# A change to a kernel

A Trainium2 kernel in raw Bass. Each change is traced through the code before it is run; then its result is given, and at the end why.

## The inputs

From the reference program:

~~~python
kernel_name = 'mk_audio_tower_d1_tok_audfeat1024_r4_bd32a4'
~~~

The reference program's inputs, by name, type and shape:

~~~text
x: float32 [16, 375, 256]
L0_tok_W: float32 [512, 256]
L0_tok_b: float32 [256]
L0_ffn_sim_matrix: float32 [256, 8]
L0_ffn_gates: float32 [8]
L0_ffn_q_proj: float32 [8, 256, 128]
L0_ffn_k_proj: float32 [8, 256, 128]
L0_ffn_v_proj: float32 [8, 256, 128]
L0_ffn_o_proj: float32 [8, 128, 256]
~~~

## The kernel

This version passes the check below. Parts that the changes do not touch are left out, as marked.

~~~python
import math
from contextlib import ExitStack
import concourse.bass as bass
from concourse import mybir
P = 128
ALU = mybir.AluOpType
ACT = mybir.ActivationFunctionType
F32 = mybir.dt.float32
F16 = mybir.dt.float16
AX_X = mybir.AxisListType.X
X_SCALE = 2.0 ** 6
LN_SCALE = 2.0 ** 11
W_SCALE = 2.0 ** 8
R_SCALE = 2.0 ** 4
Q_SCALE = 2.0 ** 4
P_SCALE = 2.0 ** 13
# ... lines 17 to 20 left out
def audio_tower_kernel(nc, x, tok_w, tok_b, sim_matrix, gates, q_proj, k_proj, v_proj, o_proj, out):
    B, T1, C = x.shape
    T = T1 - 1
    E, _, D = q_proj.shape
    NT = -(-T // P)
    TP = NT * P
    LAST = T - (NT - 1) * P
    NC = C // P
    PAIRS = NT * E // 2
    KEYS = [min((i + 1) * P, T) for i in range(NT)]
    S_OFF = [P * i * (i + 1) // 2 for i in range(NT)]
    PT_OFF = [sum(TP - P * jj for jj in range(j)) for j in range(NT)]
    PW = S_OFF[-1] + TP
    SCORE_SCALE = 1.0 / (Q_SCALE * Q_SCALE * math.sqrt(D))
    LOG_P = math.log(P_SCALE)
    with ExitStack() as ctx:
        def sb(name, shape, dt=F32):
            return ctx.enter_context(nc.sbuf_tensor(name, shape, dt))
        def sem(name):
            return ctx.enter_context(nc.semaphore(name))
        h = sb("h", [P, B, NT, C])
        w_qkv = sb("w_qkv", [P, 2, 3, NC, E, D], F16)
        w_o = sb("w_o", [P, 2, E * C], F16)
        w_tok = sb("w_tok", [P, 2, NC, C], F16)
        w_sim = sb("w_sim", [P, NC, 2, E], F16)
        ident = sb("ident", [P, P])
        ident16 = sb("ident16", [P, P], F16)
        causal = sb("causal", [P, TP])
# ... lines 49 to 54 left out
        region_a = sb("region_a", [P, 3 * NT * TP + PW])
        region_b = sb("region_b", [P, 4 * NT * C])
        region_c = sb("region_c", [P, 2 * NT * C + E * C])
        def part(region, start, *dims):
            flat = region[:, start:start + math.prod(dims)]
            names = "abcd"[:len(dims)]
            sizes = {k: n for k, n in zip(names[1:], dims[1:])}
            return flat.rearrange(f"p ({' '.join(names)}) -> p {' '.join(names)}", **sizes)
        xin = part(region_c, 0, 2, NT, C)
        xinT = sb("xinT", [P, 2, 2, NC, TP], F16)
# ... lines 65 to 67 left out
        xs = [part(region_b, n * NT * C, NT, C) for n in (0, 1)]
        xhl = [sb(f"xhl{n}", [P, 2, NT, C + 2 * (2 - n)], F16) for n in (1, 2)]
        sum_column = sb("sum_column", [P, NT])
        xT = [sb(f"xT{n}", [P, 2, NC, TP], F16) for n in (1, 2)]
        rnorm_row = sb("rnorm_row", [P, TP])
        inv_norms = part(region_a, 0, NT, TP)
        cosine = part(region_a, NT * TP, NT, T)
        exp1 = part(region_a, 2 * NT * TP, NT, T)
        exp1_hl = sb("exp1_hl", [P, 2, NT, TP], F16)
        inv_sum1 = sb("inv_sum1", [P, NT])
        hx_scaled = part(region_b, 2 * NT * C, NT, C)
        hx = part(region_b, 3 * NT * C, NT, C)
        last_sum = part(region_b, 3 * NT * C, 2, C)
# ... lines 81 to 84 left out
        mask16 = sb("mask16", [P, NT, P], F16)
        maskT = sb("maskT", [E, TP], F16)
        mask_all = sb("mask_all", [P, E, TP], F16)
        route_w = sb("route_w", [P, B, NT, E])
        xm = sb("xm", [P, E, 2 * NC, TP], F16)
        qT = sb("qT", [P, 2, TP], F16)
        kT = sb("kT", [P, 2, TP], F16)
        vT = sb("vT", [P, 2, TP], F16)
        v_tok = sb("v_tok", [P, 2, NT, D], F16)
        scores = region_a[:, 3 * NT * TP:3 * NT * TP + PW]
        row_max = sb("row_max", [P, NT])
        neg_max = sb("neg_max", [P, NT])
        exp2 = sb("exp2", [P, PW])
        exp2_hl = sb("exp2_hl", [P, 2, PW], F16)
        sum2 = sb("sum2", [P, NT])
        sum2_scaled = sb("sum2_scaled", [P, NT])
# ... lines 101 to 107 stand in the diff
        stage_qkv = stage.rearrange("p (m c e d) -> p m c e d", m=3, c=NC, e=E)
        w_qkv_hi, w_qkv_lo = (w_qkv[:, k, :, :, :, :].rearrange("p m c e d -> p (m c e d)") for k in range(2))
        def qkv_pieces(flat):
            return flat.rearrange("p (n w) -> p n w", n=3 * NC)
        stage_o = part(region_c, 2 * NT * C, 2, E * C // 2)
        stage_tok = part(region_b, E * C, 2, NC, C)
        stage_sim = sb("stage_sim", [P, 4, NC, E])
        sim_norm = sb("sim_norm", [P, 4, E])
        gate_tmp = sb("gate_tmp", [P, 3, E])
        RR = 32 + B
        read_x = region_b[0:B, E * C // 2:E * C // 2 + C]
        read_bias = region_b[0:RR, E * C // 2 + C:E * C // 2 + 2 * C]
        read_row = region_b[0:RR, E * C // 2 + 2 * C:E * C // 2 + 3 * C]
        read_xT = sb("read_xT", [P, NC, RR])
        read_hl = sb("read_hl", [P, C], F16)
        pick32 = sb("pick32", [P, B])
        pick = sb("pick", [P, B, 1], F16)
        d_rnorm = nc.dram_tensor("d_rnorm", [B, TP], F32, kind="Internal").ap()
        d_mask = nc.dram_tensor("d_mask", [B, E * TP], F16, kind="Internal").ap()
        bank = [ctx.enter_context(nc.psum_tensor(f"bank{i}", [P, 512], F32)) for i in range(8)]
        qkv_bank = [bank[0], bank[1], bank[5]]
        out_bank = [bank[2], bank[3]]
        work = [bank[4], bank[5]]
        turn = [bank[6], bank[7]]
        att_bank = [bank[5], bank[4], bank[7]]
        last_bank = [bank[4], bank[6], bank[7]]
        def as16(b, n):
            return b[:, 0:n // 2].bitcast(F16)
# ... lines 136 to 232 left out
        s_pv_done = sem("pv_done")
        s_ao_hi = sem("ao_hi")
        s_ao_lo = sem("ao_lo")
# ... lines 236 to 238 left out
        s_pair_done = sem("pair_done")
        s_pair_added = sem("pair_added")
        s_pair_scaled = sem("pair_scaled")
        s_tile_summed = sem("tile_summed")
# ... lines 243 to 261 left out
            with loop_engine.Fori(3, B - 1) as i:
                step(i, i + 1, i, i - 1, i - 2)
            step(B - 1, None, B - 1, B - 2, B - 3)
            step(B, None, None, B - 1, B - 2)
            step(B + 1, None, None, None, B - 1)
        RP = 8
        def early(m):
            return isinstance(m, int) and m == 0
        def second(m):
            return isinstance(m, int) and m == 1
        def final(b):
            return isinstance(b, int) and b == B - 1
# ... lines 274 to 280 stand in the diff
        @block.sync
        def _(sp):
            def load(b, par, waits):
                if waits:
                    sp.wait_ge(s_in_turned, (b - 1) * NC).then_inc(s_sp_passed, 1)
                load_whole_tiles(b, par)
                load_rest(b, par)
            def load_whole_tiles(b, par):
                sem_in = s_x_loaded1 if par else s_x_loaded0
                sp.dma_start(xin[:, par, 0:NT - 1, :],
                             x[b, 1:1 + (NT - 1) * P, :].rearrange("(t p) c -> p t c", p=P)).then_inc(sem_in, 16)
            def load_rest(b, par):
# ... lines 293 to 299 left out
            def norms_in(g):
                sp.wait_ge(s_rn_stored, 16 * (g + 1)).then_inc(s_sp_passed, 1)
                if later(g):
                    sp.wait_ge(s_invn_ready, NT * g).then_inc(s_sp_passed, 1)
                sp.dma_start(rnorm_row[:, :], d_rnorm[g, :].partition_broadcast(P)).then_inc(s_rn_loaded, 16)
            def mask_around(f):
# ... lines 306 to 308 left out
                if later(f):
                    sp.wait_ge(s_xm_ready, E * f).then_inc(s_sp_passed, 1)
                for k in range(2):
                    sp.dma_start(mask_all[:, k * (E // 2):(k + 1) * (E // 2), :].rearrange("p e t -> p (e t)"),
                                 d_mask[f, k * (E // 2) * TP:(k + 1) * (E // 2) * TP].partition_broadcast(P)).then_inc(
# ... lines 314 to 337 left out
            def store(n, t):
                if final(n) and t == NT - 1:
# ... lines 340 to 358 left out
        def _(pool):
# ... lines 360 to 379 left out
            for b in (qT, kT, vT, aoT):
# ... lines 381 to 386 left out
            g.affine_select(out=causal[:, TP - P:TP], in_=causal[:, TP - P:TP], compare_op=ALU.is_ge, fill=MASKED,
# ... lines 388 to 391 left out
            g.tensor_copy(xhl[0][:, 0, :, C:C + 1], sum_column[:, :].unsqueeze(2))
# ... lines 393 to 397 left out
            def norm_rows(n, b, scale, floor):
                sm, v, chain = small[n], moments[n][:, :, 1], (s_pool1, s_pool2)[n]
                per = 5
                pool.wait_ge((s_moments1, s_moments2)[n], NT * (b + 1)).then_inc(s_pool_passed, 1)
                g.tensor_scalar(sm[:, 0, :], v, LN_EPS, None, ALU.add).then_inc(chain, 1)
                pool.wait_ge(chain, per * b + 1).then_inc(s_pool_passed, 1)
                g.tensor_tensor(sm[:, 1, :], sm[:, 0, :], m_half[:, :], ALU.pow).then_inc(chain, 1)
                pool.wait_ge(chain, per * b + 2).then_inc(s_pool_passed, 1)
                g.tensor_scalar(sm[:, 4, :], sm[:, 1, :], LN_SCALE, None, ALU.mult).then_inc((s_scale1, s_scale2)[n], 1)
                g.tensor_tensor(sm[:, 2, :], v, sm[:, 1, :], ALU.mult).then_inc(chain, 1)
                pool.wait_ge(chain, per * b + 3).then_inc(s_pool_passed, 1)
                g.tensor_tensor(sm[:, 3, :], sm[:, 2, :], sm[:, 1, :], ALU.mult).then_inc(chain, 1)
                pool.wait_ge(chain, per * b + 4).then_inc(s_pool_passed, 1)
                g.tensor_scalar(sm[:, 2, :], sm[:, 3, :], C * scale, floor * scale, ALU.mult, ALU.max).then_inc(chain, 1)
                pool.wait_ge(chain, per * b + 5).then_inc(s_pool_passed, 1)
                if n == 0 and later(b):
# ... lines 414 to 416 left out
            def low_1(b):
                pool.wait_ge(s_hi1, b + 1).then_inc(s_pool_passed, 1)
                if later(b):
                    pool.wait_ge(s_att_done, NT * b).then_inc(s_pool_passed, 1)
                g.tensor_tensor(xhl[0][:, 1, :, 0:C], xs[0][:, :, :], xhl[0][:, 0, :, 0:C],
                                ALU.subtract).then_inc(s_lo1, 1)
            def route_weights(b):
                at = [0]
                per = 6
                def after(ins):
                    ins.then_inc(s_weigh_pool, 1)
                    at[0] += 1
                    pool.wait_ge(s_weigh_pool, per * b + at[0]).then_inc(s_pool_passed, 1)
                mask = lg[:, 8, :, :]
                pool.wait_ge(s_mask_ready, 2 * (b + 1)).then_inc(s_pool_passed, 1)
                after(g.tensor_tensor(lg[:, 9, :, :], lg[:, 4, :, :], mask, ALU.mult))
                after(g.tensor_scalar(lg[:, 7, :, :], mask, -1.0, 1e9, ALU.add, ALU.mult))
                after(g.tensor_tensor(lg[:, 9, :, :], lg[:, 9, :, :], lg[:, 7, :, :], ALU.add))
                pool.wait_ge(s_weigh_dve, 3 * b + 1).then_inc(s_pool_passed, 1)
                after(g.tensor_tensor(lg[:, 6, :, :], lg[:, 9, :, :],
                                      row3[:, 2, :].unsqueeze(2).broadcast_to([P, NT, E]), ALU.subtract))
                pool.wait_ge(s_weigh_dve, 3 * b + 3).then_inc(s_pool_passed, 1)
                after(g.tensor_tensor(lg[:, 9, :, :], lg[:, 7, :, :],
                                      row3[:, 4, :].unsqueeze(2).broadcast_to([P, NT, E]), ALU.mult))
# ... lines 441 to 447 stand in the diff
                pool.wait_ge(s_tile_summed, per * n + 2 * t + 1).then_inc(s_pool_passed, 1)
                g.tensor_tensor(prod_sum[:, 2, :], prod_sum[:, 0, :], prod_sum[:, 1, :], ALU.add).then_inc(s_tile_summed, 1)
                pool.wait_ge(s_tile_summed, per * n + 2 * t + 2).then_inc(s_pool_passed, 1)
                pool.wait_ge(s_pair_added, PAIRS * n + (t + 1) * (E // 2)).then_inc(s_pool_passed, 1)
                g.tensor_tensor(h[:, n, t, :], prod_sum[:, 2, :], h[:, n, t, :], ALU.add).then_inc(s_tile_ready, 1)
            def rest_of_residual(f):
                if later(f):
                    pool.wait_ge(s_h2_ready, NT * f).then_inc(s_pool_passed, 1)
                g.tensor_scalar(hx_scaled[:, :, :], xs[0][:, :, :], 1.0 / LN_SCALE, None, ALU.mult).then_inc(s_hx_s, 1)
                pool.wait_ge(s_hx_s, f + 1).then_inc(s_pool_passed, 1)
                g.tensor_tensor(hx[:, :, :], hx_scaled[:, :, :], h[:, f, :, :], ALU.add).then_inc(s_hx_ready, 1)
            def spread_norms(b):
                pool.wait_ge(s_rn_loaded, 16 * (b + 1)).then_inc(s_pool_passed, 1)
                if later(b):
                    pool.wait_ge(s_cos_ready, NT * b).then_inc(s_pool_passed, 1)
                for t in range(NT):
                    g.tensor_scalar(inv_norms[:, t, t * P:TP].rearrange("p (a b) -> p a b", a=NT - t),
                                    rnorm_row[:, :].rearrange("p (b a) -> p a b", a=NT)[:, t:NT, :], small[0][:, 5, t:t + 1],
                                    1.0 / COS_EPS, ALU.mult, ALU.min).then_inc(s_invn_ready, 1)
            def low_probs(n):
                if later(n):
                    pool.wait_ge(s_pT_lo_turned, n).then_inc(s_pool_passed, 1)
                for i in range(NT):
                    pool.wait_ge(s_exp2_hi, NT * n + i + 1).then_inc(s_pool_passed, 1)
                    sl = slice(S_OFF[i], S_OFF[i] + KEYS[i])
                    done = g.tensor_tensor(exp2_hl[:, 1, sl], exp2[:, sl], exp2_hl[:, 0, sl], ALU.subtract)
                done.then_inc(s_exp2_lo, 1)
            def step(i, g1, f, m, n):
                if f is not None and not early(m):
                    rest_of_residual(f)
                if n is not None and not final(n):
# ... lines 479 to 493 left out
                if n is not None:
                    add_tile(n, 1)
                    if final(m):
                        low_probs(m)
                    if not final(n):
# ... lines 499 to 511 left out
        def _(act):
# ... lines 513 to 523 left out
            a.activation(w_tok[:, 0, :, :], stage_tok[:, 0, :, :], ACT.Copy, scale=W_SCALE).then_inc(s_tokw_hi, 1)
            def split_in(b, par):
                for c in range(NC):
# ... lines 527 to 529 left out
                    a.activation(xinT[:, par, 0, c, :], bank[2 + c][:, 0:TP], ACT.Copy, scale=X_SCALE).then_inc(s_in_hi, 1)
            def gelu(b):
                act.wait_ge(s_tok_first, b + 1)
                a.activation(h[:, b, 0:NT - 1, :], bank[0][:, :].rearrange("p (t c) -> p t c", t=NT - 1), ACT.Gelu,
                             scale=1.0 / (X_SCALE * W_SCALE)).then_inc(s_h_first, 1)
                act.wait_ge(s_tok_done, b + 1)
                a.activation(h[0:LAST, b, NT - 1, :], bank[1][0:LAST, 0:C], ACT.Gelu,
                             scale=1.0 / (X_SCALE * W_SCALE)).then_inc(s_h_ready, 1)
            def slot(b, par, piece=None):
                if b is not B - 1:
                    split_in(b + 1, 1 - par)
                if piece is not None:
                    a.activation(qkv_pieces(w_qkv_hi)[:, piece, :], qkv_pieces(stage)[:, piece, :], ACT.Copy,
                                 scale=W_SCALE).then_inc(s_w_hi, 1)
                gelu(b)
            def high(n, b):
                act.wait_ge((s_xs1, s_xs2)[n], NT * (b + 1))
                if later(b):
                    act.wait_ge((s_att_done, s_turned2_hi)[n], (NT, 1)[n] * b)
                a.activation(xhl[n][:, 0, :, 0:C], xs[n][:, :, :], ACT.Copy).then_inc((s_hi1, s_hi2)[n], 1)
            def head_high(dst, src, done, count, ready, waits, scale):
                act.wait_ge(done, count)
                for q, v in waits:
                    act.wait_ge(q, v)
                a.activation(dst[:, 0, 0:T], src[:, 0:T], ACT.Copy, scale=scale).then_inc(ready, 1)
            qkv_out = 1.0 / (LN_SCALE * W_SCALE) * Q_SCALE
            def turned_rows(f):
                act.wait_ge(s_turned1_hi, f + 1)
                if later(f):
                    act.wait_ge(s_dots_done, NT * f)
                a.activation(xT[0][:, 0, :, :].rearrange("p c t -> p (c t)"), as16(turn[0], NC * TP),
                             ACT.Copy).then_inc(s_T1_hi, 1)
                act.wait_ge(s_turned1_lo, f + 1)
                a.activation(xT[0][:, 1, :, :].rearrange("p c t -> p (c t)"), as16(turn[1], NC * TP),
                             ACT.Copy).then_inc(s_T1_lo, 1)
            def exp_cosines(f):
                for t in range(NT):
                    act.wait_ge(s_cos_ready, NT * f + t + 1)
                    if t == 0 and later(f):
                        act.wait_ge(s_exp1_lo, NT * f)
                        act.wait_ge(s_att_done, NT * f)
                    a.activation(exp1[:, t, t * P:T], cosine[:, t, t * P:T], ACT.Exp, bias=log_p[:, :],
                                 scale=1.0 / (LN_SCALE * LN_SCALE))
                    a.activation(exp1_hl[:, 0, t, t * P:T], cosine[:, t, t * P:T], ACT.Exp, bias=log_p[:, :],
                                 scale=1.0 / (LN_SCALE * LN_SCALE)).then_inc(s_exp1_hi, 1)
            def turned_rows_2(f):
                act.wait_ge(s_turned2_hi, f + 1)
                if later(f):
                    act.wait_ge(s_xm_ready, E * f)
                a.activation(xT[1][:, 0, :, :].rearrange("p c t -> p (c t)"), as16(turn[0], NC * TP),
                             ACT.Copy).then_inc(s_T2_hi, 1)
            def turned_mask(f):
                act.wait_ge(s_mask_turned, f + 1)
                if later(f):
                    act.wait_ge(s_mask_stored, 16 * f)
                a.activation(maskT[:, :], as16(turn[1], TP)[0:E, :], ACT.Copy).then_inc(s_mask_row, 1)
# ... lines 586 to 588 left out
            def exp_scores(n, i):
                act.wait_ge(s_scores_out, NT * n + i + 1)
                a.activation(neg_max[:, i:i + 1], row_max[:, i:i + 1], ACT.Identity, bias=log_p[:, :],
                             scale=-SCORE_SCALE).then_inc(s_negmax_ready, 1)
                act.wait_ge(s_negmax_ready, NT * n + i + 1)
                if i == 0:
                    if later(n):
                        act.wait_ge(s_pT_lo_turned, n)
                        act.wait_ge(s_sum2_s, n)
                        act.wait_ge(s_exp2_lo, n)
                sl = slice(S_OFF[i], S_OFF[i] + KEYS[i])
                a.activation(exp2[:, sl], scores[:, sl], ACT.Exp, bias=neg_max[:, i:i + 1],
                             scale=SCORE_SCALE, accum_out=sum2[:, i:i + 1]).then_inc(s_exp2_full, 1)
                a.activation(exp2_hl[:, 0, sl], scores[:, sl], ACT.Exp, bias=neg_max[:, i:i + 1],
                             scale=SCORE_SCALE).then_inc(s_exp2_hi, 1)
            def turned_probs(n):
                act.wait_ge(s_pT_hi_turned, n + 1)
                if later(n):
# ... lines 607 to 613 stand in the diff
                        if p == 0:
# ... lines 615 to 624 stand in the diff
                if f is not None:
                    if not early(m):
                        exp_cosines(f)
                if n is not None:
                    if not final(n):
# ... lines 630 to 637 stand in the diff
                    head_high(qT, qkv_bank[0], s_q_done, m + 1, s_q_hi,
                              [(s_scores_done, NT * m)] if later(m) else [], qkv_out)
                if f is not None:
                    turned_rows_2(f)
                scale_pairs(0, 2)
                if early(m):
                    high(0, g1)
                if f is not None:
                    turned_mask(f)
                scale_pairs(2, 3)
                if f is not None:
                    route_exp(f)
                scale_pairs(3, 5)
                if g1 is not None and not early(m):
                    high(0, g1)
                scale_pairs(5, 6)
                if m is not None:
                    head_high(kT, qkv_bank[1], s_k_done, m + 1, s_k_hi,
# ... lines 656 to 669 stand in the diff
                    turned_rows(g1)
                if m is not None and not final(m):
                    high_v()
            split_in(0, 0)
            act.wait_ge(s_zeroed, 2)
            act.wait_ge(s_consts, 2)
            load_weights(0, q_proj)
            slot(0, 0)
            load_weights(1, k_proj)
            slot(1, 1)
            load_weights(2, v_proj)
            slot(2, 0)
# ... lines 682 to 690 left out
            a.activation(w_sim[:, :, 0, :], stage_sim[:, 3, :, :], ACT.Copy).then_inc(s_sim_hi, 1)
            act.wait_ge(s_small_loaded, 16 * (NC + 1))
            a.activation(gate_tmp[:, 1, :], gate_tmp[:, 0, :], ACT.Exp, scale=-1.0).then_inc(s_gate_exp, 1)
# ... lines 694 to 709 left out
            for k in range(2):
                a.activation(w_o[:, 0, k * (E * C // 2):(k + 1) * (E * C // 2)], stage_o[:, k, :], ACT.Copy,
                             scale=W_SCALE).then_inc(s_w_hi, 1)
            pipeline(act, step)
        @block.vector
        def _(dve):
# ... lines 716 to 728 left out
            for at in (0, 32):
                v.tensor_copy(read_xT[:, :, at:at + B],
                              bank[4][:, 0:NC * B].rearrange("p (c b) -> p c b", c=NC)).then_inc(s_setup_dve, 1)
# ... lines 732 to 736 left out
            v.tensor_tensor(read_row[:, :], bank[4][0:RR, 0:C], read_bias[:, :], ALU.add).then_inc(s_setup_dve, 1)
# ... lines 738 to 742 left out
            def split_low(b, par):
                for c in range(NC):
                    dve.wait_ge(s_in_hi, NC * b + c + 1)
                    v.scalar_tensor_tensor(xinT[:, par, 1, c, :], bank[2 + c][:, 0:TP], X_SCALE, xinT[:, par, 0, c, :],
# ... lines 747 to 754 left out
            def output_weights_low(k):
                sl = slice(k * (E * C // 2), (k + 1) * (E * C // 2))
# ... lines 757 to 786 left out
            def norm_apply(n, b):
                dve.wait_ge((s_scale1, s_scale2)[n], b + 1)
                if later(b):
                    dve.wait_ge((s_lo1, s_lo2)[n], b)
                if n == 0 and later(b):
                    dve.wait_ge(s_hx_ready, b).then_inc(s_dve_passed, 1)
                for t in range(NT):
                    v.tensor_scalar(xs[n][:, t, :], h[:, b, t, :], moments[n][:, t, 0:1], small[n][:, 4, t:t + 1],
                                    ALU.subtract, ALU.mult).then_inc((s_xs1, s_xs2)[n], 1)
            def head_low(dst, src, hi, count, ready, scale):
                dve.wait_ge(hi, count)
                v.scalar_tensor_tensor(dst[:, 1, 0:T], src[:, 0:T], scale, dst[:, 0, 0:T],
                                       ALU.mult, ALU.subtract).then_inc(ready, 1)
            qkv_out = 1.0 / (LN_SCALE * W_SCALE) * Q_SCALE
            def add_pair(n, p):
                t, e0 = p // (E // 2), 2 * (p % (E // 2))
# ... lines 803 to 813 stand in the diff
                add_pair(n, first + 2)
                dve.wait_ge(s_last_summed, 1)
                dve.wait_ge(s_pair_added, PAIRS * n + first + 3)
                v.tensor_tensor(h[:, n, t, :], last_sum[:, 0, :], h[:, n, t, :], ALU.add).then_inc(s_last_summed, 1)
                dve.wait_ge(s_last_summed, 2)
                add_pair(n, first + 3)
                v.tensor_tensor(last_sum[:, 1, :], p_of[:, 2, :], p_of[:, 3, :], ALU.add).then_inc(s_last_summed, 1)
                dve.wait_ge(s_last_summed, 3)
                dve.wait_ge(s_pair_added, PAIRS * (n + 1))
                v.tensor_tensor(h[:, n, t, :], last_sum[:, 1, :], h[:, n, t, :], ALU.add).then_inc(s_last_ready, 1)
            def route(b):
                at = [0]
# ... lines 826 to 829 left out
                L, M = lg[:, 2, :, :], lg[:, 3, :, :]
# ... lines 831 to 841 left out
                if later(b):
                    dve.wait_ge(s_weigh_pool, 6 * b)
                after(v.tensor_tensor(L, lg[:, 1, :, :], sig[:, :].unsqueeze(1).broadcast_to([P, NT, E]), ALU.subtract))
                v.tensor_scalar(M, L, 0.0, None, ALU.is_gt)
# ... lines 846 to 848 left out
                v.tensor_reduce(row3[:, 0, :], M, AX_X, ALU.max)
# ... lines 850 to 859 left out
                if later(b):
                    dve.wait_ge(s_mask_turned, b)
                v.tensor_tensor(mask16[:, :, 0:E], lg[:, 0, :, :], M, ALU.add).then_inc(s_mask_ready, 1)
                v.tensor_tensor(lg[:, 8, :, :], lg[:, 0, :, :], M, ALU.add).then_inc(s_mask_ready, 1)
                assert at[0] == RP
            def mask_tokens(b, e):
# ... lines 866 to 870 left out
                if later(b):
# ... lines 872 to 875 left out
            def cosines(f, t):
                dve.wait_ge(s_invn_ready, NT * f + t + 1)
                dve.wait_ge(s_dots_done, NT * f + t + 1)
                if t == 0 and later(f):
# ... lines 880 to 882 left out
            def exp_low(f, t):
                dve.wait_ge(s_exp1_hi, NT * f + t + 1)
                if t == 0 and later(f):
# ... lines 886 to 888 left out
            def exp_lower(f):
                dve.wait_ge(s_exp1_turned, f + 1)
                turned = as16(turn[1], NC * TP).rearrange("p (a w) -> p a w", a=2)
# ... lines 892 to 894 left out
            def residual(f):
                dve.wait_ge(s_hx_ready, f + 1).then_inc(s_dve_passed, 1)
                for t in range(NT):
                    rows = P if t < NT - 1 else LAST
                    dve.wait_ge(s_att_done, NT * f + t + 1)
                    v.reciprocal(inv_sum1[0:rows, t:t + 1], att_bank[t][0:rows, C:C + 1]).then_inc(s_sum1_i, 1)
                    dve.wait_ge(s_sum1_i, NT * f + t + 1)
                    v.scalar_tensor_tensor(h[0:rows, f, t, :], att_bank[t][0:rows, 0:C], inv_sum1[0:rows, t:t + 1],
# ... lines 903 to 910 left out
            def low_2(f):
                dve.wait_ge(s_hi2, f + 1)
                if later(f):
# ... lines 914 to 916 left out
            def turned_low_2(f):
                dve.wait_ge(s_turned2_lo, f + 1)
                v.tensor_copy(xT[1][:, 1, :, :].rearrange("p c t -> p (c t)"),
                              as16(turn[1], NC * TP)).then_inc(s_T2_lo, 1)
# ... lines 921 to 928 left out
            def mask_scores(n, i, src):
                dve.wait_ge(s_scores_done, NT * n + i + 1).then_inc(s_dve_passed, 1)
                if i == 0 and later(n):
                    dve.wait_ge(s_exp2_hi, NT * n).then_inc(s_dve_passed, 1)
                    dve.wait_ge(s_negmax_ready, NT * n).then_inc(s_dve_passed, 1)
                v.tensor_tensor_reduce(scores[:, S_OFF[i]:S_OFF[i] + KEYS[i]], src[:, 0:KEYS[i]],
                                       causal[:, TP - P - i * P:TP - P - i * P + KEYS[i]], 1.0, -3e38,
                                       ALU.add, ALU.max, row_max[:, i:i + 1]).then_inc(s_scores_out, 1)
            def turned_values(n):
                dve.wait_ge(s_v_turned, n + 1)
                if later(n):
                    dve.wait_ge(s_pv_done, n)
                v.tensor_copy(v_tok[:, :, :, :].rearrange("p a t d -> p (a t d)"),
                              as16(bank[4] if final(n) else turn[0], 2 * NT * D)).then_inc(s_v_tok_ready, 1)
            def turned_probs_low(n):
                dve.wait_ge(s_pT_lo_turned, n + 1)
                if final(n):
                    dve.wait_ge(s_pv_done, n)
                v.tensor_copy(pT[:, 1, :], as16(turn[0], PW)).then_inc(s_pT_lo, 1)
            def step(i, g1, f, m, n):
                def pairs(a, b):
                    if n is not None:
                        for p in range(a, b):
                            add_pair(n, p)
# ... lines 953 to 961 left out
                if n is not None:
                    for i in range(NT) if not final(n) else ():
                        if i == NT - 1:
                            F(exp_low, 2)
                            F(exp_lower)
                        mask_scores(n, i, out_bank[i % 2])
                elif f is not None and not early(m):
                    exp_low(f, 2)
                    exp_lower(f)
                if g1 is not None:
                    norm_stats(0, g1)
                if n is not None and not final(n):
                    turned_values(n)
                F(residual)
                if n is not None and not final(n):
                    turned_probs_low(n)
# ... lines 978 to 984 stand in the diff
                if n is not None:
# ... lines 986 to 995 stand in the diff
                pairs(0, 1)
                if early(m):
                    norm_apply(0, g1)
                F(route)
                if early(m):
                    output_weights_low(0)
                    output_weights_low(1)
                pairs(1, 3)
                F(weight_max)
                pairs(3, 4)
                F(weight_sum)
                if g1 is not None and not early(m):
                    norm_apply(0, g1)
                pairs(4, 6)
                if m is not None:
                    head_low(kT, qkv_bank[1], s_k_hi, m + 1, s_k_lo, qkv_out)
                if final(m):
# ... lines 1013 to 1024 stand in the diff
                    last_tile(n)
                    return
                for e in range(E):
                    if e < 6:
                        pairs(6 + e, 7 + e)
                    if f is not None:
                        mask_tokens(f, e)
                    if early(m) and e == 0:
                        head_low(vT, qkv_bank[2], s_v_hi, m + 1, s_v_lo, qkv_out)
                    if early(m) and e == 3:
                        cosines(g1, 0)
                    if early(m) and e == 4:
# ... lines 1037 to 1040 left out
                    if e == E - 2 and m is not None and not early(m):
                        head_low(vT, qkv_bank[2], s_v_hi, m + 1, s_v_lo, qkv_out)
# ... lines 1043 to 1045 left out
            v.tensor_copy(sim_norm[:, 0, :], bank[5][:, 0:E]).then_inc(s_setup_dve, 1)
# ... lines 1047 to 1092 left out
        def _(pe):
            t_ = nc.tensor
            def turn_in(b, par):
                pe.wait_ge(s_x_loaded1 if par else s_x_loaded0, 16 * LOADS * (b // 2 + 1) if isinstance(b, int)
                           else (b + (2 - par)) * (8 * LOADS))
                for c in range(NC):
                    if later(b):
                        pe.wait_ge(s_in_lo, NC * (b - 1) + c + 1)
                    for t in range(NT):
                        last = t_.transpose(bank[2 + c][:, t * P:(t + 1) * P], xin[:, par, t, c * P:(c + 1) * P], ident[:, :])
                    last.then_inc(s_in_turned, 1)
            def project(b, par):
                pe.wait_ge(s_in_lo, NC * (b + 1))
                for t in range(NT):
                    if later(b) and t == 0:
                        pe.wait_ge(s_h_first, b)
                    if later(b) and t == NT - 1:
                        pe.wait_ge(s_h_ready, b)
                    dst = bank[t // 2][:, (t % 2) * C:(t % 2 + 1) * C]
# ... lines 1112 to 1126 left out
            for c in range(NC):
                last = t_.transpose(bank[4][:, c * B:(c + 1) * B], read_x[:, c * P:(c + 1) * P], ident[0:B, 0:B])
# ... lines 1129 to 1131 left out
            for c in range(NC):
                last = t_.matmul(bank[4][0:RR, 0:C], read_xT[:, c, :], stage_tok[:, 1, c, :],
# ... lines 1134 to 1137 left out
            for c in range(NC):
                last = t_.matmul(bank[5][:, 0:E], ones[:, :], stage_sim[:, 1, c, :], start=(c == 0), stop=(c == NC - 1))
            last.then_inc(s_setup_pe, 1)
            def turn_rows(n, b, part, dst, done):
                for c in range(NC):
                    for t in range(NT):
                        last = t_.transpose(as16(dst, NC * TP)[:, c * TP + t * P:c * TP + (t + 1) * P],
                                            xhl[n][:, part, t, c * P:(c + 1) * P], ident16[:, :])
# ... lines 1146 to 1154 left out
            def split_product(dst, left, right, starts, stops, done=None):
                k = 0
                for lp, rp in ((0, 0), (0, 1), (1, 0)):
                    last = t_.matmul(dst, left[lp], right[rp], start=(starts and k == 0), stop=(stops and k == 2),
                                     skip_group_check=True)
                    k += 1
                if done is not None:
                    last.then_inc(done, 1)
            def unit(m, which, e):
# ... lines 1164 to 1166 left out
                if e == 0:
                    if which == 0 and later(m):
                        pe.wait_ge(s_q_lo, m)
                    if which == 1 and later(m):
                        pe.wait_ge(s_k_lo, m)
                    if which == 2 and later(m):
                        pe.wait_ge(s_v_lo, m)
                dst = qkv_bank[which][:, 0:T]
                for c in range(NC):
                    split_product(dst, [w_qkv[:, p, which, c, e, :] for p in range(2)],
# ... lines 1177 to 1179 left out
            def dots(f, t, m=None):
                if t == 1 and m is not None and later(m):
                    pe.wait_ge(s_v_lo, m)
                if t == 0:
                    pe.wait_ge(s_T1_hi, f + 1)
                    pe.wait_ge(s_T1_lo, f + 1)
                    if later(f):
# ... lines 1187 to 1189 left out
                for c in range(NC):
                    split_product(work[t % 2][:, t * P:T], [xT[0][:, p, c, t * P:(t + 1) * P] for p in range(2)],
                                  [xT[0][:, p, c, t * P:T] for p in range(2)], c == 0, c == NC - 1,
                                  s_dots_done if c == NC - 1 else None)
            def turn_exp(f):
                pe.wait_ge(s_exp1_lo, NT * f + NT - 1)
                k = 0
                for p in range(2):
                    for j in range(1, NT):
                        for i in range(j):
                            last = t_.transpose(as16(turn[1], NC * TP)[:, k * P:(k + 1) * P],
# ... lines 1201 to 1203 left out
            def attend(f, t):
# ... lines 1205 to 1208 left out
                for j in range(NT):
                    for k, (ep, xp, n) in enumerate(((0, 0, C + 1), (0, 1, C), (1, 0, C + 1))):
# ... lines 1211 to 1226 left out
            def turn_mask(f):
                pe.wait_ge(s_mask_ready, 2 * (f + 1))
                pe.wait_ge(s_T2_lo, f + 1)
                for t in range(NT):
                    last = t_.transpose(as16(turn[1], TP)[:, t * P:(t + 1) * P], mask16[:, t, :], ident16[:, :])
                last.then_inc(s_mask_turned, 1)
            def score(n, i):
                if i == 0:
                    pe.wait_ge(s_q_lo, n + 1)
                    pe.wait_ge(s_k_lo, n + 1)
                    if later(n):
                        pe.wait_ge(s_pair_added, PAIRS * n)
                if i == 2:
                    pe.wait_ge(s_scores_out, NT * n + 1)
                split_product(out_bank[i % 2][:, 0:KEYS[i]], [qT[:, p, i * P:(i + 1) * P] for p in range(2)],
                              [kT[:, p, 0:KEYS[i]] for p in range(2)], True, True, s_scores_done)
            def last_scores(n):
                pe.wait_ge(s_q_lo, n + 1)
                pe.wait_ge(s_k_lo, n + 1)
                for i in range(NT):
                    split_product(last_bank[i][:, 0:KEYS[i]], [qT[:, p, i * P:(i + 1) * P] for p in range(2)],
                                  [kT[:, p, 0:KEYS[i]] for p in range(2)], True, True, s_scores_done)
            def turn_v(n):
                pe.wait_ge(s_v_hi, n + 1)
                pe.wait_ge(s_v_lo, n + 1)
                for p in range(2):
                    for t in range(NT):
                        last = t_.transpose(as16(bank[4] if final(n) else turn[0], 2 * NT * D)[:, (p * NT + t) * D:(p * NT + t + 1) * D],
                                                vT[:, p, t * P:(t + 1) * P], ident16[:, :])
                last.then_inc(s_v_turned, 1)
            def turn_probs(n, f=None):
                pe.wait_ge(s_exp2_hi, NT * (n + 1))
                pe.wait_ge(s_exp2_lo, n + 1)
                if final(n):
# ... lines 1261 to 1272 left out
            def probs_v(n):
                pe.wait_ge(s_pT_hi, n + 1)
                pe.wait_ge(s_pT_lo, n + 1)
                pe.wait_ge(s_v_tok_ready, n + 1)
                for j in range(NT):
                    nq = T - j * P
                    split_product(probs_bank(n)[:, j * P:T], [v_tok[:, p, j, :] for p in range(2)],
                                  [pT[:, p, PT_OFF[j]:PT_OFF[j] + nq] for p in range(2)], j == 0, j == NT - 1,
                                  s_pv_done if j == NT - 1 else None)
            def pair(n, p):
                t, q = p // (E // 2), p % (E // 2)
                if p == 0:
                    if not later(n):
                        pe.wait_ge(s_w_lo, 3 * NC + 2)
# ... lines 1287 to 1295 stand in the diff
                    if f is not None:
                        fn(f, *a)
                def M(*us):
                    if m is not None:
                        for u in us:
                            unit(m, u // E, u % E)
# ... lines 1302 to 1307 stand in the diff
                    M(5)
                    for t in range(NT):
                        attend(f, t)
                    M(*range(6, 13))
                    pe.wait_ge(s_hi2, f + 1)
                    turn_rows(1, f, 0, turn[0], s_turned2_hi)
                    M(13)
                    pe.wait_ge(s_lo2, f + 1)
                    turn_rows(1, f, 1, turn[1], s_turned2_lo)
                    M(14)
                    logits(f)
                    M(*range(15, 19))
                    turn_mask(f)
                    M(*range(19, 22))
                    turn_first(g1)
                    M(22, 23)
                    return
                M(0)
                F(dots, 0)
                F(dots, 1, m)
                M(*(1, 2, 3) if second(m) else (1,))
                F(dots, 2)
                if not final(n):
                    N(score, 0)
                    N(score, 1)
                if not second(m):
                    M(2)
                F(turn_exp)
                if not second(m):
                    M(3)
                if not final(n):
                    N(score, 2)
                if f is not None:
                    pe.wait_ge(s_T1_hi, f + 1)
                elif n == B - 2:
                    pe.wait_ge(s_logits_out, B)
                    pe.wait_ge(s_mask_row, B)
                N(turn_v)
                M(4)
                for t in range(NT):
                    F(attend, t)
                M(5)
                if f is None:
                    M(6, 7)
                if not final(n):
                    N(turn_probs, f)
                M(8 if f is None else 6)
                N(probs_v)
                if f is not None:
                    M(7, 8)
# ... lines 1358 to 1362 left out
                M(9)
                if f is not None:
                    pe.wait_ge(s_lo2, f + 1)
                    turn_rows(1, f, 1, turn[1], s_turned2_lo)
                N(pair, 0)
                M(10)
                F(logits)
                N(pair, 1)
                M(11, 12)
                N(pair, 2)
                M(13)
                F(turn_mask)
                N(pair, 3)
                M(14)
                N(pair, 4)
# ... lines 1378 to 1392 stand in the diff
                    N(pair, 6 + k)
                if g1 is not None:
                    turn_first(g1)
                M(22, 23)
            pe.wait_ge(s_tokw_lo, 1)
            pe.wait_ge(s_setup_dve, 6)
            pe.wait_ge(s_picked, 4)
            slot(0, 0)
            slot(1, 1)
            slot(2, 0)
            looped_slots(pe, slot)
            turn_first(0)
# ... lines 1405 to 1436 left out
def kernel(**inputs):
# ... lines 1438 to 1447 left out
    B, T1, C = inputs['x'].shape
    args.append(nc.dram_tensor("out_0_dram", (B, T1 - 1, C), _mybir.dt.from_np(_np.dtype('float32')),
# ... lines 1450 to 1453 left out
~~~

## The check

Each version is built for the chip and then run in the instruction-level simulator with its race detector on. The run must end, and the outputs must be finite and agree with the reference within bounds. A version can fail by a data race, a semaphore race, a deadlock, NaN or inf, wrong values, a read of memory that it has not written, or a refusal by the build. The simulator fills memory that was never written with NaN and refuses most reads of bytes that still belong to an earlier tile. The race detector takes semaphore waits and drains, with what follows from them, as order. Queue order serves between TensorE's matmuls and transposes, except in the row-tile case below; on another engine it does not order a compute instruction's write after an earlier compute instruction's read, whatever the distance. It also counts as data races, when nothing orders them, two engines on one PSUM bank and 32-partition quadrant, reads included; two matmuls from different row tiles of one tiling mode into one bank and quadrant; and two Pool instructions in which different Q7 cores both read or both write the same 16 partitions, the cores being counted from each operand's start partition. A wait on an engine's compute instruction covers its earlier compute instructions. Most reads of SBUF or PSUM bytes last written under another tensor's name are refused, padding included.

## Change 1, to the kernel above

~~~diff
--- before.py
+++ after.py
@@ -101,7 +101,9 @@
         inv_sum2 = sb("inv_sum2", [P, NT])
         pT = sb("pT", [P, 2, PW], F16)
         aoT = sb("aoT", [P, 2, TP], F16)
+        aoT_last = region_a[:, 0:TP].bitcast(F16).rearrange("p (a t) -> p a t", a=2)
         out_w = sb("out_w", [P, NT, E])
+        out_w_last = part(region_a, TP, NT, E)
         prod = part(region_c, 0, 2, E // 2, C)
         prod_sum = part(region_c, E * C, 3, C)
         stage = xm[:, :, :, :].rearrange("p e m t -> p (e m t)")[:, 0:2 * (3 * NC * E * D)].bitcast(F32)
@@ -274,7 +276,13 @@
         def probs_bank(n):
             return qkv_bank[2] if final(n) else out_bank[1]
         def pair_bank(n, p):
-            return (out_bank + [bank[0], bank[1]])[p % 4] if final(n) else out_bank[p % 2]
+            return ([bank[0], bank[1]] + out_bank)[p % 4] if final(n) else out_bank[p % 2]
+        def heads_out(n):
+            return aoT_last if final(n) else aoT
+        def weights_out(n):
+            return out_w_last if final(n) else out_w
+        def prod_buf(n, t):
+            return (t + 1) % 2 if final(n) else t % 2
         def later(b):
             return not isinstance(b, int) or b > 0
         block = ctx.enter_context(nc.Block())
@@ -441,7 +449,7 @@
                 after(g.tensor_tensor(route_w[:, b, :, :], lg[:, 9, :, :], mask, ALU.mult))
                 assert at[0] == per
             def add_tile(n, t):
-                buf, per = t % 2, 2 * NT
+                buf, per = prod_buf(n, t), 2 * NT
                 pool.wait_ge(s_pair_scaled, PAIRS * n + (t + 1) * (E // 2)).then_inc(s_pool_passed, 1)
                 g.tensor_tensor(prod_sum[:, 0:2, :], prod[:, buf, 0:2, :], prod[:, buf, 2:4, :],
                                 ALU.add).then_inc(s_tile_summed, 1)
@@ -607,7 +615,7 @@
                     act.wait_ge(s_pv_done, n)
                 a.activation(pT[:, 0, :], as16(turn[1], PW), ACT.Copy).then_inc(s_pT_hi, 1)
             def step(i, g1, f, m, n):
-                def scale_pairs(lo, hi):
+                def scale_pairs(lo, hi, n=n):
                     for p in range(lo, hi) if n is not None else ():
                         t, q = p // (E // 2), p % (E // 2)
                         act.wait_ge(s_pair_done, PAIRS * n + p + 1)
@@ -615,10 +623,12 @@
                             act.wait_ge(s_out_w_ready, n + 1)
                         if q == 0 and t == 2:
                             act.wait_ge(s_tile_summed, 2 * NT * n + 1)
+                        elif q == 0 and final(n):
+                            act.wait_ge(s_tile_summed, 2 * NT * n - (3 if t == 0 else 1))
                         elif q == 0 and later(n):
                             act.wait_ge(s_tile_summed, 2 * NT * n - (1 if t == 0 else 3))
-                        a.activation(prod[:, t % 2, q, :], pair_bank(n, p)[:, C:2 * C], ACT.Copy,
-                                     scale=out_w[:, t, 2 * q + 1:2 * q + 2]).then_inc(s_pair_scaled, 1)
+                        a.activation(prod[:, prod_buf(n, t), q, :], pair_bank(n, p)[:, C:2 * C], ACT.Copy,
+                                     scale=weights_out(n)[:, t, 2 * q + 1:2 * q + 2]).then_inc(s_pair_scaled, 1)
                 def high_v():
                     head_high(vT, qkv_bank[2], s_v_done, E * (m + 1), s_v_hi,
                               [(s_v_turned, m)] if later(m) else [], qkv_out)
@@ -630,8 +640,10 @@
                         for i in range(NT):
                             exp_scores(n, i)
                         turned_probs(n)
-                    head_high(aoT, probs_bank(n), s_pv_done, n + 1, s_ao_hi,
-                              [(s_pair_done, PAIRS * n)] if later(n) else [], 1.0 / (P_SCALE * Q_SCALE))
+                    head_high(heads_out(n), probs_bank(n), s_pv_done, n + 1, s_ao_hi,
+                              [(s_pair_done, PAIRS * n)] if later(n) and not final(n) else [], 1.0 / (P_SCALE * Q_SCALE))
+                    if final(n):
+                        scale_pairs(10, PAIRS, n - 1)
                 if f is not None:
                     high(1, f)
                 if m is not None:
@@ -656,14 +668,12 @@
                               [(s_scores_done, NT * m)] if later(m) else [], qkv_out)
                 if final(m):
                     scale_pairs(6, 8)
-                    exp_scores(m, 0)
+                    for i in range(NT):
+                        exp_scores(m, i)
+                    high_v()
                     scale_pairs(8, 9)
-                    exp_scores(m, 1)
+                    turned_probs(m)
                     scale_pairs(9, 10)
-                    exp_scores(m, 2)
-                    high_v()
-                    turned_probs(m)
-                    scale_pairs(10, 12)
                 else:
                     scale_pairs(6, PAIRS)
                 if g1 is not None:
@@ -803,11 +813,11 @@
                 dve.wait_ge(s_pair_scaled, PAIRS * n + p + 1)
                 if e0:
                     dve.wait_ge(s_pair_added, PAIRS * n + p)
-                v.scalar_tensor_tensor(h[:, n, t, :], pair_bank(n, p)[:, 0:C], out_w[:, t, e0:e0 + 1], h[:, n, t, :],
+                v.scalar_tensor_tensor(h[:, n, t, :], pair_bank(n, p)[:, 0:C], weights_out(n)[:, t, e0:e0 + 1], h[:, n, t, :],
                                        ALU.mult, ALU.add).then_inc(s_pair_added, 1)
             def last_tile(n):
                 t, first = NT - 1, PAIRS - E // 2
-                p_of = prod[:, t % 2, :, :]
+                p_of = prod[:, prod_buf(n, t), :, :]
                 add_pair(n, first)
                 add_pair(n, first + 1)
                 v.tensor_tensor(last_sum[:, 0, :], p_of[:, 0, :], p_of[:, 1, :], ALU.add).then_inc(s_last_summed, 1)
@@ -978,7 +988,7 @@
                 if f is not None:
                     norm_apply(1, f)
                 if n is not None:
-                    head_low(aoT, probs_bank(n), s_ao_hi, n + 1, s_ao_lo, 1.0 / (P_SCALE * Q_SCALE))
+                    head_low(heads_out(n), probs_bank(n), s_ao_hi, n + 1, s_ao_lo, 1.0 / (P_SCALE * Q_SCALE))
                     v.tensor_scalar(sum2_scaled[:, :], sum2[:, :], W_SCALE / P_SCALE, None,
                                     ALU.mult).then_inc(s_sum2_s, 1)
                 F(low_2)
@@ -986,10 +996,13 @@
                     dve.wait_ge(s_sum2_s, n + 1)
                     v.reciprocal(inv_sum2[:, :], sum2_scaled[:, :]).then_inc(s_sum2_i, 1)
                     dve.wait_ge(s_sum2_i, n + 1)
-                    v.tensor_tensor(out_w[:, :, :], route_w[:, n, :, :],
+                    v.tensor_tensor(weights_out(n)[:, :, :], route_w[:, n, :, :],
                                     inv_sum2[:, :].unsqueeze(2).broadcast_to([P, NT, E]),
                                     ALU.mult).then_inc(s_out_w_ready, 1)
                     dve.wait_ge(s_out_w_ready, n + 1)
+                    if final(n):
+                        add_pair(n - 1, 10)
+                        add_pair(n - 1, 11)
                 if m is not None:
                     head_low(qT, qkv_bank[0], s_q_hi, m + 1, s_q_lo, qkv_out)
                 F(turned_low_2)
@@ -1013,12 +1026,11 @@
                     pairs(6, 8)
                     for i in range(NT):
                         mask_scores(m, i, last_bank[i])
-                    pairs(8, 10)
                     head_low(vT, qkv_bank[2], s_v_hi, m + 1, s_v_lo, qkv_out)
+                    pairs(8, 9)
                     turned_probs_low(m)
-                    pairs(10, 11)
                     turned_values(m)
-                    pairs(11, 12)
+                    pairs(9, 10)
                     return
                 if final(n):
                     pairs(6, 8)
@@ -1287,9 +1299,11 @@
                     pe.wait_ge(s_ao_hi, n + 1)
                     pe.wait_ge(s_ao_lo, n + 1)
                 ahead = 4 if final(n) else 2
+                if final(n) and p in (2, 3):
+                    pe.wait_ge(s_pair_added, PAIRS * n + p - 3)
                 if p >= ahead:
                     pe.wait_ge(s_pair_added, PAIRS * n + p - ahead + 1)
-                split_product(pair_bank(n, p)[:, :], [aoT[:, k, t * P:(t + 1) * P] for k in range(2)],
+                split_product(pair_bank(n, p)[:, :], [heads_out(n)[:, k, t * P:(t + 1) * P] for k in range(2)],
                               [w_o[:, k, 2 * q * C:(2 * q + 2) * C] for k in range(2)], True, True, s_pair_done)
             def step(i, g1, f, m, n):
                 def F(fn, *a):
@@ -1302,6 +1316,10 @@
                 def N(fn, *a):
                     if n is not None:
                         fn(n, *a)
+                if final(n):
+                    for p in range(PAIRS):
+                        pair(n, p)
+                    return
                 if early(m):
                     M(*range(5))
                     turn_exp(f)
@@ -1378,15 +1396,19 @@
                 M(15)
                 N(pair, 5)
                 if final(m):
-                    for k in range(4):
-                        M(16 + k)
-                        N(pair, 6 + k)
-                        if k == 1:
-                            last_scores(m)
-                    M(20, 21, 22, 23)
+                    M(16)
+                    pair(n, 6)
+                    M(17)
+                    pair(n, 7)
+                    last_scores(m)
+                    M(*range(18, 24))
+                    pair(n, 8)
                     turn_probs(m)
-                    N(pair, 10)
-                    N(pair, 11)
+                    turn_v(m)
+                    pair(n, 9)
+                    probs_v(m)
+                    pair(n, 10)
+                    pair(n, 11)
                     return
                 for k in range(6):
                     M(16 + k)
~~~

### Trace

1. The diff, hunk by hunk.
 - Names: `aoT_last` is fp32 columns 0..TP of `region_a` seen as fp16. `out_w_last` is the next NT*E fp32.
 - `pair_bank` for the final batch starts with banks 0, 1, then 2, 3. `heads_out`, `weights_out` and `prod_buf` choose buffers.
 - Pool `add_tile`: buffer through `prod_buf`.
 - ACT `scale_pairs`: an `n` argument, new `s_tile_summed` counts, new buffers.
 - ACT `step(B)`: head goes to `aoT_last` without the `s_pair_done` wait, then pairs 10, 11 of batch B-2.
 - ACT `final(m)`: all three `exp_scores`, `high_v`, pair 8, `turned_probs`, pair 9.
 - DVE `add_pair` and `last_tile`: new buffers.
 - DVE `step(B)`: `head_low` and `weights_out`, then pairs 10, 11 of B-2.
 - DVE `final(m)`: order of pairs 8, 9 and the turned copies.
 - PE `pair`: a wait for p = 2, 3, and left operand `heads_out`. PE `step(B)` becomes twelve pairs. PE `final(m)` gains `turn_v` and `probs_v`.

2. Shapes. `M(22, 23)` closes the 3E units, so E = 8. With NT = 3, PAIRS = 12 and TP = 384. A [P,512] bank holds two tiles of C, so C = 256. `aoT_last` takes 384 fp32, which is 768 fp16 = 2 x 384. `out_w_last` is fp32 384..408. Both lie inside `inv_norms` (0..1152), of the same tensor `region_a`, so no foreign name is read and both are in bounds.

3. Does anything still read `inv_norms` when the new values arrive? Its reader is `cosines(B-1, t)` on DVE. The ACT head waits `s_pv_done` >= B, which follows `s_v_tok_ready` and `s_pT_lo` from DVE instructions well after those cosines. `out_w_last` is written after DVE waits `s_sum2_s` >= B, itself later on DVE. Both orders hold.

4. Does the `prod` rotation collide? Batch B-2 uses buffers 0, 1, 0 and the final batch 1, 0, 1. With n = B-1, final t=0 follows tile 1 of n-1, whose first sum is count 6(n-1)+3 = 6n-3, and the line subtracts 3. Final t=1 follows tile 2 of n-1, count 6n-1, and the line subtracts 1. Final t=2 waits 6n+1, the first sum of t=0. All match.

5. Do the banks collide? Pairs 10 and 11 of B-2 use banks 2 and 3. Final p=2 waits `PAIRS*n - 1`, when pair 10 is added; p=3 waits `PAIRS*n`, when pair 11 is added. Each add also waited for `s_pair_scaled`, so ACT's read is covered. Final p=0 and 1 use banks 0 and 1, last read by the q and k heads; `s_ao_hi` and `s_ao_lo` are later on ACT and DVE. For p >= 4, `s_pair_added` >= 12n+p-3 covers pair p-4. Closed.

6. Is there a cycle in `step(B-1)`?
 - PE issues pairs 6 and 7, `last_scores` and units 18..23, then pair 8 (needs 7 added), `turn_probs`, `turn_v` and pair 9 (needs 8 added).
 - DVE gives 8 adds before `mask_scores`.
 - ACT does its exponentials, then `high_v` after unit 23. PE reaches that unit before pair 8.
 - `low_probs(m)` on Pool follows `add_tile(n, 1)`, which needs pairs up to 7.
 - `turn_v` needs `s_v_lo`, which DVE gives before pair 8. `probs_v` needs the turned copies, issued before DVE's pair 9.
 - Pair 10 needs 9 adds and pair 11 needs 10, both from `pairs(8, 9)` and `pairs(9, 10)`.

7. `step(B)`: ACT's head waits `s_pv_done` >= B, and PE issued `probs_v` before pair 10. ACT then scales 10 and 11 while DVE reaches its adds after `out_w_last`, which waits only for the head and `sum2`. The adds for n-1 select `out_w`, not the new view. No cycle appears. The Pool line for tile 2 of B-2 is left out.

8. Do `turn_v` and `probs_v` collide in banks 4 and 5? Bank 4 held score tile 0, read by `mask_scores` before the DVE low v head; `turn_v` waits `s_v_lo`. Bank 5 held v, read by `high_v` and `head_low`, and the same wait covers both. Closed.

9. Who writes every byte of `aoT_last` that PE reads? `head_high` writes `dst[:, 0, 0:T]` and `head_low` writes `dst[:, 1, 0:T]`. PE reads `heads_out(n)[:, k, t * P:(t + 1) * P]`. At t = 2 that is columns 256..383, so T..383 are read as well. `residual` uses `LAST` rows on the last tile, and `KEYS` takes a min with T, which point to T < TP. The setup loop `for b in (qT, kT, vT, aoT):` lists `aoT` but not the new view; its body is left out. No added line clears the tail of `aoT_last`.

10. What lies in the tail? `spread_norms(B-1)` at t=0 writes `inv_norms[:, 0, 0:384]` in fp32, so the bytes are written, under the same name. For k=0, fp16 columns T..383 overlay fp32 columns T/2..191. They hold products of two real tokens' inverse norms. With random low mantissa bits, the low half of such an fp32 read as fp16 would have all five exponent bits set about once in 32. With such bits, a tail column of low halves, which has 128 partitions, would be free of inf or NaN with chance (31/32)^128, near 2%. Many columns would be affected.

11. Where does it go? A column of the stationary operand gives one output partition, so non-finite tail values would reach only rows LAST..127 of final pairs 8..11. Valid rows stay clean. ACT reads `pair_bank(n, p)[:, C:2 * C]` on all 128 rows into `prod`. DVE adds all rows into `h[:, n, t, :]`. The old `aoT` is in the setup loop. The store lines are left out; they presumably send only LAST rows, so the outputs may stay finite while NaN arises inside the run.

12. Weighing. Waits, bank turns and buffer rotation close. The remaining doubt is the uncleared tail of `aoT_last`: raw fp32 inverse norms read as fp16 by pair 8 of the final batch, which would produce inf or NaN when T < TP if their low mantissa bits are random. The forecast is a non-finite value on the way; if only the stored rows counted, the version would pass.

Verdict before the run: it produces NaN or inf (chance of passing: 30 in 100).

### Result

The version passed the check. It also gave the right result on a Trainium2 chip.

## Why change 1 passed

A near version failed with a data race:

~~~text
PsumBankConflict: PSUM bank conflict (core 0): Activation READ(bank5) and the earlier PE WRITE(bank5) both use PSUM bank 5, partitions 0-31, and nothing orders them: the earlier instruction is PE instruction #5311 and engine Activation is only synchronized with PE instructions through #5292.
Prior Instruction I-5238 :  PE Matmult out=[dt.float32@bank5_set+256:[[512, 128], [1, 118]]] in=[dt.float16@pT_set+640:[[1536, 128], [1, 118]], dt.float16@v_tok_set+256:[[768, 128], [1, 128]]] start_tensor_calc=False stop_tensor_calc=False tile_size=(128, 128) tile_position=(0, 0) 
[cut]
~~~

From that version to this one:

~~~diff
--- before.py
+++ after.py
@@ -277,5 +277,5 @@
             return qkv_bank[2] if final(n) else out_bank[1]
         def pair_bank(n, p):
-            return (out_bank + [bank[0], bank[1]])[p % 4] if final(n) else out_bank[p % 2]
+            return ([bank[0], bank[1]] + out_bank)[p % 4] if final(n) else out_bank[p % 2]
         def heads_out(n):
             return aoT_last if final(n) else aoT
@@ -1300,4 +1300,6 @@
                     pe.wait_ge(s_ao_lo, n + 1)
                 ahead = 4 if final(n) else 2
+                if final(n) and p in (2, 3):
+                    pe.wait_ge(s_pair_added, PAIRS * n + p - 3)
                 if p >= ahead:
                     pe.wait_ge(s_pair_added, PAIRS * n + p - ahead + 1)
@@ -1315,4 +1317,8 @@
                     if n is not None:
                         fn(n, *a)
+                if final(n):
+                    for p in range(PAIRS):
+                        pair(n, p)
+                    return
                 if early(m):
                     M(*range(5))
@@ -1405,8 +1411,4 @@
                     pair(n, 11)
                     return
-                if final(n):
-                    for p in range(PAIRS):
-                        pair(n, p)
-                    return
                 for k in range(6):
                     M(16 + k)
~~~

The place most easily broken is PE's last step. The change moves `turn_v(m)` and `probs_v(m)` of the final batch into the `final(m)` step, `step(B, None, None, B - 1, B - 2)`. The general body of `step` still has `N(turn_v)` and `N(probs_v)`. In the next call, `step(B + 1, None, None, None, B - 1)`, `final(n)` now issues twelve pairs and returns before that body.

In the near version the same return stands after the body, so both helpers run twice for batch B-1, and `N(pair, 0)` to `N(pair, 5)` are issued before the twelve pairs as well. ACT's head reads `probs_bank(n)`, bank 5, after `s_pv_done` >= `n + 1`. The first `probs_v` already meets that, so nothing orders the second one's writes against the read. By the message's rule, that is a bank conflict.

The numbers fit. After PE #5292, pairs 10 and 11 take 6 instructions, the repeated `turn_v` 6, and `probs_v` 3 for each j. The first matmul of j=2 is then #5311. The message gives `bank5_set+256`, width 118, `pT_set+640` and `v_tok_set+256`, which are j=2, T - 256 with T = 374, `PT_OFF[2]` = 640, and the high half of v.

With the early return, the only final `probs_v` is the one that ACT's wait covers. The other differing lines, the order in `pair_bank` and the wait for p = 2 and 3, concern banks 0 to 3 and not this message. The Trainium skill's PSUM page makes such a collision a real hardware error. This version also ran correctly on the chip.

The trace in hindsight. The facts in step 9 hold; the forecast drawn from them in step 12 went wrong. The tail columns of `aoT_last` do hold raw inverse-norm bytes, but a stationary column feeds only its own output partition. With LAST = 118 those are rows 118 to 127 of pairs 8 to 11. The later operations shown, into `prod` and `h`, work row by row, and `out` is allocated as `(B, T1 - 1, C)`, so it has no rows for padding. Step 11 nearly said this, yet step 12 forecast NaN or inf, on step 10's assumption of random mantissas.

Step 10's "Many columns" is ten fp16 columns in each half, five of them low halves of fp32 words, and its 2% assumes random mantissas.

Steps 1, 6 and 7 also name the steps one too low: by the calls printed before `RP = 8`, `final(m)` holds in `step(B, ...)` and `final(n)` in `step(B + 1, ...)`. Steps 6 to 8 never asked whether moved calls are still issued in `step(B + 1, ...)`. Step 1 noted "twelve pairs" without weighing where the return stands. Following `N(turn_v)` and `N(probs_v)` with `n` = B-1 would have shown what it prevents.

To carry over. When a call moves to an earlier pipeline step, walk the old step's whole body and check that it is not issued again, since a cumulative semaphore wait is already met by the first issue. Before calling stale padding NaN or inf, work out what its bytes hold instead of assuming random mantissas.
